# A change to a kernel

A Trainium2 kernel in raw Bass. Each change is traced through the code before it is run; then its result is given, and at the end why.

## The inputs

From the reference program:

~~~python
kernel_name = 'mk_conv_seq_d2_conv_nchw64_24d90a'
~~~

The reference program's inputs, by name, type and shape:

~~~text
x: float32 [8, 64, 256, 256]
L0_conv_qk_w: float32 [128, 64]
L0_conv_qk_b: float32 [128]
L0_conv_v_w: float32 [64, 64]
L0_conv_v_b: float32 [64]
L0_conv_out_w: float32 [64, 64]
L0_conv_out_b: float32 [64]
L0_conv_ms1_w: float32 [32, 64, 3, 3]
L0_conv_ms1_b: float32 [32]
L0_conv_ms2_w: float32 [64, 32]
L0_conv_ms2_b: float32 [64]
L0_conv_se1_w: float32 [4, 64]
L0_conv_se1_b: float32 [4]
L0_conv_se2_w: float32 [64, 4]
L0_conv_se2_b: float32 [64]
L0_conv_ln_g: float32 [64]
L0_conv_ln_b: float32 [64]
L0_conv_fc1_w: float32 [64, 64]
L0_conv_fc1_b: float32 [64]
L0_conv_fc2_w: float32 [64, 64]
L0_conv_fc2_b: float32 [64]
L1_conv_w1: float32 [64, 64, 20, 20]
~~~

## The kernel

This version passes the check below. Parts that the changes do not touch are left out, as marked.

~~~python
from contextlib import ExitStack
import numpy as np
import concourse.bass as bass
from concourse import mybir
F32 = mybir.dt.float32
ALU = mybir.AluOpType
ACT = mybir.ActivationFunctionType
AX_X = mybir.AxisListType.X
B, C, H, W = 8, 64, 256, 256
PAIRS = B // 2
WS = 8
STRIPS = H // WS
WIN = W // WS
HALF = W // 2
PX = WS * W
HID = C // 2
# ... lines 17 to 25 left out
CH = 4
BANK = 512
# ... lines 28 to 36 left out
def shape_constants():
    two_pi = 2 * np.pi
    ident = np.eye(128)
    ang = two_pi * np.outer(np.arange(W), np.arange(M)) / W
# ... lines 41 to 52 left out
    inv = (inv.reshape(64, H) @ blur_matrix(H).T) * (0.5 / (H * W))
    inv = np.concatenate([inv, inv], 0)
    keep = np.r_[0:KEPT_LO, W - KEPT_HI:W]
    c = np.cos(two_pi * np.outer(m, np.arange(W)) / W)
    s = np.sin(two_pi * np.outer(m, np.arange(W)) / W)
    invc = np.zeros((64, 2, W))
    invc[0:M1, 0], invc[32:32 + M1, 0], invc[0:M1, 1], invc[32:32 + M1, 1] = c, -s, -s, -c
    invc = (invc @ blur_matrix(W).T)[:, :, keep]
    center = np.eye(C) - 1.0 / C
    return {
        "k_ident": ident, "k_colb": colb, "k_rowb": rowb.reshape(128, -1), "k_inv": inv,
        "k_invc": invc, "k_center": np.concatenate([center, center], 1), "k_blurc": blur_matrix(C).T,
    }
def conv_layer_then_hartley_kernel(nc, t, out):
    x_pair = t["x"].rearrange("(p a) c h w -> p (a c) h w", a=2)
    blur_b = blur_matrix(B)
    comps = nc.dram_tensor("mode_columns", [PAIRS, H, COMP, 2, 2 * C], F32, kind="Internal").ap()
    top = ExitStack()
    with top:
        def keep_sb(name, shape):
            return top.enter_context(nc.sbuf_tensor(name, shape, F32))
        ident = keep_sb("ident", [128, 128])
        g_w = keep_sb("g_w", [128, 128])
# ... lines 76 to 85 stand in the diff
        fc2_b = keep_sb("fc2_b", [128, 1])
        prepare(nc, t, x_pair, locals())
        main(nc, t, x_pair, comps, locals())
        modes_and_output(nc, t, comps, out, blur_b, locals())
def prepare(nc, t, x_pair, keep):
    with ExitStack() as ctx:
        def sb(name, shape):
            return ctx.enter_context(nc.sbuf_tensor(name, shape, F32))
        def sem(name):
            return ctx.enter_context(nc.semaphore(name))
        ident, g_w, g_b = keep["ident"], keep["g_w"], keep["g_b"]
        val_w_all, val_b_all = keep["val_w_all"], keep["val_b_all"]
        conv_w, conv_b, ms2_w = keep["conv_w"], keep["conv_b"], keep["ms2_w"]
        ffn_w, ffn_b, fc2_w, same_w, fc2_b = (keep[k] for k in ("ffn_w", "ffn_b", "fc2_w", "same_w", "fc2_b"))
        PIECE = 32
        PIECES = H // PIECE
        xs = sb("xs", [128, 2, PIECE * W])
        junk = sb("junk", [128, PIECE * W])
# ... lines 104 to 112 left out
        ms1_raw = sb("ms1_raw", [HID, C * 9])
        conv_t = sb("conv_t", [128, 9, HID])
# ... lines 115 to 138 left out
        pD = ctx.enter_context(nc.psum_tensor("pD", [128, BANK], F32))
        weights_in, zeroed, placed = sem("weights_in"), sem("zeroed"), sem("placed")
        piece_in = [sem("piece_in0"), sem("piece_in1")]
        piece_sum = sem("piece_sum")
        dve, pe, act = sem("dve_step"), sem("pe_step"), sem("act_step")
        def vec(name):
            return t[name].rearrange("(c o) -> c o", o=1)
        loads = [
            (ident[:], t["k_ident"]), (center[:], t["k_center"]),
            (bq[:], vec("qk_b")[0:C]), (vb[:], vec("v_b")), (ob[:], vec("out_b")),
            (ms1_raw[:], t["ms1_w"].rearrange("o c kh kw -> o (c kh kw)")),
# ... lines 150 to 155 left out
        for a in range(2):
            lo, hi = a * C, a * C + C
            loads += [
                (wq2[:, a, :], t["qk_w"][0:C, :]), (wk2[:, a, :], t["qk_w"][C:2 * C, :]),
                (vw2[:, a, :], t["v_w"]), (se2_b[lo:hi, :], vec("se2_b")),
                (se1_t[lo:hi, :], t["se1_w"].rearrange("o c -> c o")),
                (se2_t[:, a, :], t["se2_w"].rearrange("o c -> c o")),
                (fc2b_raw[lo:hi, :], vec("fc2_b")),
            ]
            for par in range(2):
                r = par * C + a * HID
                loads += [(conv_b[r:r + HID, :], vec("ms1_b"))]
        late = []
        for a in range(2):
            for par in range(2):
                r = par * C + a * HID
                late += [(ms2_w[r:r + HID, par, a * C:a * C + C], t["ms2_w"].rearrange("o c -> c o"))]
                late += [(fc2_w[a * C:a * C + C, a, par * C:par * C + C], t["fc2_w"].rearrange("o c -> c o")),
                         (same_w[a * C:a * C + C, a, par * C:par * C + C], t["k_ident"][0:C, 0:C])]
        block = ctx.enter_context(nc.Block())
        @block.sync
        def _(sp):
            for q in range(PAIRS * PIECES):
                if q >= 2:
                    sp.wait_ge(piece_sum, q - 1)
                sp.dma_start(xs[:, q % 2, :], x_pair[q // PIECES, :, (q % PIECES) * PIECE:(q % PIECES + 1) * PIECE, :]
                             .rearrange("c h w -> c (h w)")).then_inc(piece_in[q % 2], 16)
        @block.gpsimd
        def _(pool):
            for dst, src in loads:
# ... lines 186 to 191 left out
        def _(sc):
            for q in range(PAIRS * PIECES):
# ... lines 194 to 196 left out
                sc.activation(junk[:], xs[:, q % 2, :], ACT.Copy,
                              accum_out=sums[:, q // PIECES, q % PIECES:q % PIECES + 1]).then_inc(piece_sum, 1)
            sc.wait_ge(pe, 5)
            sc.activation(hidden[:, 0, :], pC[0:SE, 0:PAIRS], ACT.Relu, bias=se1_b[:], scale=1.0 / (H * W))
            sc.activation(hidden[:, 1, :], pB[0:SE, 0:PAIRS], ACT.Relu, bias=se1_b[:], scale=1.0 / (H * W))\
# ... lines 202 to 206 left out
        def _(v):
# ... lines 208 to 212 left out
            for tile in (conv_w, ms2_w, fc2_w, same_w, ffn_w, g_w):
# ... lines 214 to 216 left out
            v.wait_ge(weights_in, 16 * len(loads))
            link(v.tensor_scalar(fc1_g[:], fc1_t[:], ln_g[:], None, ALU.mult))
            link(v.tensor_copy(ln_b_wide[:], ln_b[:].to_broadcast([C, 128])))
            v.wait_ge(pe, 1)
            for a in range(2):
                s = slice(a * C, a * C + C)
                v.tensor_scalar(g_w[s, s], pA[s, 0:C], SCALE, None, ALU.mult)
            v.tensor_scalar(g_b[:], pA[:, 2 * C:2 * C + 1], SCALE, None, ALU.mult)
# ... lines 225 to 243 stand in the diff
            link(v.tensor_copy(obv_wide[:], obv[:].to_broadcast([C, 128])))
            v.wait_ge(pe, 4)
            link(v.tensor_copy(obv_row[:], pD[:, 256:256 + C]))
            v.wait_ge(piece_sum, PAIRS * PIECES)
            link(v.tensor_reduce(gap[:], sums[:], AX_X, ALU.add))
            v.wait_ge(act, 2)
            link(v.tensor_copy(gate_wide[:], gate[0:C].rearrange("c a p -> c (a p)").unsqueeze(2)
                               .to_broadcast([C, 2 * PAIRS, 128])))
            v.wait_ge(pe, 7)
            link(v.tensor_copy(gate_row[:], pA[:, 0:2 * PAIRS * C].rearrange("q (a p c) -> q a p c", a=2, p=PAIRS)))
            for a in range(2):
                s = slice(a * C, a * C + C)
                v.tensor_tensor(val_w_all[s, :, s], gate_row[s, a], vw_plain[s, :].unsqueeze(1)
                                .to_broadcast([C, PAIRS, C]), ALU.mult)
                link(v.tensor_tensor(val_b_all[:, :, s], gate_row[:, a], obv_row[:].unsqueeze(1)
                                     .to_broadcast([128, PAIRS, C]), ALU.mult))
                link(v.tensor_tensor(val_b_all[:, :, s], val_b_all[:, :, s], ms2b_row[:].unsqueeze(1)
                                     .to_broadcast([128, PAIRS, C]), ALU.add))
        @block.tensor
        def _(p):
            def mm(o, l, r, last=False):
                i = p.matmul(o, l, r, start=True, stop=True)
                if last:
                    i.then_inc(pe, 1)
            p.wait_ge(weights_in, 16 * len(loads))
            mm(pA[:, 0:C], wq2[:].rearrange("o a c -> o (a c)"), wk2[:, 0, :])
            mm(pA[:, 2 * C:2 * C + 1], wk2[:].rearrange("o a c -> o (a c)"), bq[:], True)
            raw = ms1_raw[:].rearrange("o (c k) -> o k c", k=9)
            for k in range(9):
                for a in range(2):
                    mm(pB[a * C:a * C + C, k * HID:k * HID + HID], raw[:, k, :], ident[0:HID, 0:HID], k == 8 and a == 1)
            p.wait_ge(dve, 2)
            mm(pD[:, 0:C], center[:], fc1_g[:])
            mm(pD[:, C:2 * C], ln_b_wide[:], fc1_t[:])
            mm(pD[:, 2 * C:3 * C], vw2[:].rearrange("o a c -> o (a c)"), ow_t[:])
            mm(pD[0:C, 3 * C:3 * C + 1], ow_t[:], vb[:], True)
            p.wait_ge(dve, 5)
            mm(pD[:, 256:256 + C], obv_wide[:], ident[0:C, 0:C], True)
            p.wait_ge(dve, 7)
            for a in range(2):
                s = slice(a * C, a * C + C)
                mm((pC, pB)[a][0:SE, 0:PAIRS], se1_t[s, :], gap[s, :], a == 1)
            p.wait_ge(act, 1)
            mm(pC[:, 16:16 + 2 * PAIRS], se2_t[:].rearrange("o a c -> o (a c)"),
               hidden[:].rearrange("c a p -> c (a p)"), True)
            p.wait_ge(dve, 8)
            for i in range(2 * PAIRS):
                mm(pA[:, i * C:i * C + C], gate_wide[:, i, :], ident[0:C, 0:C], i == 2 * PAIRS - 1)
def main(nc, t, x_pair, comps, keep):
    with ExitStack() as ctx:
        def sb(name, shape):
            return ctx.enter_context(nc.sbuf_tensor(name, shape, F32))
        def ps(name):
            return ctx.enter_context(nc.psum_tensor(name, [128, BANK], F32))
        def sem(name):
            return ctx.enter_context(nc.semaphore(name))
        def sems(name, n):
            return [sem(f"{name}{i}") for i in range(n)]
# ... lines 302 to 317 stand in the diff
        hid = sb("hid", [128, 2, 4, HALF])
        x1 = sb("x1", [128, WS, W])
        ff = sb("ff", [128, TILES, 256])
        act_h = sb("act_h", [128, TILES, 128])
        stats = sb("stats", [128, TILES, 2, 6])
        dmean = sb("dmean", [128, TILES, 2])
        msum = sb("msum", [128, TILES, 2])
        dsq = sb("dsq", [128, TILES, 2])
        vare = sb("vare", [128, TILES, 2])
        rstd = sb("rstd", [128, TILES, 2])
        minus_half = sb("minus_half", [128, TILES, 2])
        colb = sb("colb", [128, 2, COMP])
        zs = sb("zs", [128, 2, BANK])
        proj = [ps("proj0"), ps("proj1")]
        wide = [ps("wide0"), ps("wide1")]
        acc = [ps("acc0"), ps("acc1")]
        scr = [ps("scr0"), ps("scr1")]
        x_in = sems("x_in", 2)
# ... lines 336 to 376 stand in the diff
                with sp.Fori(0, STRIPS // 2 - 1) as i:
                    for j in range(2):
                        s = sp.snap(i * 2 + (1 + j))
                        load(pair, s, sp.snap(n0 + s), (1 + j) % 2)
                load(pair, STRIPS - 1, sp.snap(n0 + (STRIPS - 1)), 1, last=True)
        @block.gpsimd
        def _(pool):
            pool.memset(minus_half[:], -0.5)
            def attention(n1):
                for j in range(CH):
                    pool.wait_ge(s_rec[j], n1)
                    pool.tensor_tensor(prob[:, j], prob[:, j], rden[:, j].unsqueeze(2).to_broadcast([128, 8, 64]),
                                       ALU.mult).then_inc(s_nrm[j], 1)
# ... lines 390 to 398 stand in the diff
                    attention(n0)
                    with eng.Fori(0, STRIPS // 2 - 1) as i:
                        for j in range(2):
                            n1 = eng.snap(n0 + i * 2 + (1 + j))
                            attention(n1)
                            feed_forward(eng.snap(n1 - 1))
                    last = eng.snap(n0 + (STRIPS - 1))
                    attention(last)
# ... lines 407 to 410 left out
        def _(sc):
            def attention(n1):
                relu(n1, 0)
                for j in range(CH):
                    sc.wait_ge(g_ps[j], n1)
                    sc.activation(g[:, 8 * j:8 * j + 8].rearrange("c k w -> c (k w)"), proj[j % 2][:],
                                  ACT.Identity, bias=g_b[:]).then_inc(g_sb[j], 1)
                for j in range(CH):
                    sc.wait_ge(s_sub[j], n1)
                    sc.activation(prob[:, j], prob[:, j], ACT.Exp).then_inc(s_exp[j], 1)
                relu(n1, 1)
            def relu(n1, q):
                sc.wait_ge(c_ps[q], n1)
                sc.activation(hid[:, q], wide[q][:].rearrange("c (r w) -> c r w", r=4), ACT.Relu,
                              bias=conv_b[:]).then_inc(c_sb[q], 1)
# ... lines 426 to 441 stand in the diff
                    if r == 0:
                        sc.wait_ge(z_out, m32)
                    sc.activation(zs[0:COMP, r, :], wide[r][0:COMP, :], ACT.Identity)
                    sc.activation(zs[64:64 + COMP, r, :], wide[r][64:64 + COMP, :], ACT.Identity).then_inc(z_sb[r], 1)
            def store(pair, s, m1):
                sc.wait_ge(z_sb[0], m1 + 1)
                sc.wait_ge(z_sb[1], m1 + 1)
                for part in range(2):
                    sc.dma_start(zv[pair, s, part], zs[64 * part:64 * part + COMP].rearrange(
                        "k g (r c) -> k (g r) c", r=4)).then_inc(z_out, 16)
            def whole(pair, s, m1):
                gelu(m1)
                components(m1, sc.snap(m1 * 32))
                store(pair, s, m1)
            sc.sem_inc(z_out, 32)
            sc.sem_inc(z_sb[0], 1)
            sc.sem_inc(z_sb[1], 1)
            with sc.Fori(0, PAIRS) as pair:
                n0 = sc.snap(pair * STRIPS + 1)
                attention(n0)
                transposed(n0)
                with sc.Fori(0, STRIPS // 2 - 1) as i:
                    for j in range(2):
                        s = sc.snap(i * 2 + (1 + j))
                        n1 = sc.snap(n0 + s)
                        m1 = sc.snap(n1 - 1)
                        attention(n1)
                        token_major(m1)
                        transposed(n1)
                        whole(pair, sc.snap(s - 1), m1)
                last = sc.snap(n0 + (STRIPS - 1))
                before = sc.snap(last - 1)
                attention(last)
                token_major(before)
                transposed(last)
                whole(pair, STRIPS - 2, before)
                token_major(last)
                whole(pair, STRIPS - 1, last)
            sc.wait_ge(z_out, 32 * (PAIRS * STRIPS + 1))
# ... lines 481 to 488 stand in the diff
                    v.tensor_tensor(val[:, j], proj[j % 2][:].rearrange("c (r w) -> c r w", r=4),
                                    val_b[:].unsqueeze(1).to_broadcast([128, 4, 128]), ALU.add).then_inc(v_sb[j], 1)
            def softmax(n1):
                for j in range(CH):
                    scores = scr[j % 2][:].rearrange("c (r w) -> c r w", r=8)
                    v.wait_ge(s_ps[j], n1)
                    v.tensor_reduce(mx[:, j], scores, AX_X, ALU.max).then_inc(s_max[j], 1)
                    v.wait_ge(s_max[j], n1)
                    v.tensor_tensor(prob[:, j], scores, mx[:, j].unsqueeze(2).to_broadcast([128, 8, 64]),
                                    ALU.subtract).then_inc(s_sub[j], 1)
                for j in range(CH):
                    v.wait_ge(s_exp[j], n1)
# ... lines 501 to 507 stand in the diff
                        for a in range(2):
                            st = v.bn_stats(stats[:, tl, a, :], ff[:, tl, a * C:a * C + C])
                st.then_inc(stat_ok, 1)
                v.wait_ge(stat_ok, m1)
                v.tensor_tensor(dmean[:], stats[:, :, :, 1], stats[:, :, :, 4], ALU.subtract).then_inc(dm_ok, 1)
                v.tensor_tensor(msum[:], stats[:, :, :, 2], stats[:, :, :, 5], ALU.add).then_inc(dm_ok, 1)
                v.wait_ge(dm_ok, m1 + m1)
                v.scalar_tensor_tensor(out=dsq[:], in0=dmean[:], scalar=0.25, in1=dmean[:], op0=ALU.mult,
                                       op1=ALU.mult).then_inc(q_ok, 1)
                v.tensor_scalar(msum[:], msum[:], 1.0 / C, LN_EPS, ALU.mult, ALU.add).then_inc(ve_ok, 1)
# ... lines 518 to 570 stand in the diff
                return p.matmul(o, l, r, start=start, stop=stop, skip_group_check=True)
            def project(n1):
                for j in range(CH):
                    if j >= 2:
                        p.wait_ge(g_sb[j - 2], n1)
                    p.wait_ge(xw_sb[j], n1)
                    mm(proj[j % 2][:], g_w[:], xw[:, 8 * j:8 * j + 8].rearrange("c k w -> c (k w)")).then_inc(g_ps[j], 1)
                for j in range(CH):
                    if j < 2:
# ... lines 580 to 609 stand in the diff
                    p.wait_ge(s_nrm[j], n1)
                    if j < 2:
                        p.wait_ge(v_sb[j + 2], n1)
                    else:
                        p.wait_ge(t_sb[j - 2], n1)
                    for k in range(4):
# ... lines 616 to 654 stand in the diff
                for r in range(2):
                    for e in range(2):
                        tl = slice(8 * r + e, 8 * r + 8, 2)
# ... lines 658 to 665 stand in the diff
                scores(n1)
                p.wait_ge(z_sb[1], z1)
# ... lines 668 to 679 stand in the diff
                with p.Fori(0, STRIPS // 2 - 1) as i:
# ... lines 681 to 693 stand in the diff
                p.wait_ge(z_sb[0], last)
                p.wait_ge(z_sb[1], last)
                token_major(last, last)
                components(last)
def modes_and_output(nc, t, comps, out, blur_b, keep):
    with ExitStack() as ctx:
        def sb(name, shape):
            return ctx.enter_context(nc.sbuf_tensor(name, shape, F32))
        def sem(name):
            return ctx.enter_context(nc.semaphore(name))
# ... lines 704 to 708 left out
        consts = sem("tail_consts")
        with ExitStack() as c2:
# ... lines 711 to 716 left out
            def _(sp):
                sp.dma_start(rowb[:].rearrange("p a b c d -> p (a b c d)"), t["k_rowb"]).then_inc(consts, 16)
                with sp.Fori(0, PAIRS) as pair:
                    sp.wait_ge(d_ps, pair + 1)
                    for half in range(2):
                        sp.dma_start(comp_in[half][:], comps[pair, half * 128:half * 128 + 128])\
                            .then_inc(loaded[half], 16)
            @block.tensor
            def _(p):
                p.sem_inc(d_ps, 1)
                p.wait_ge(consts, 16)
                with p.Fori(0, PAIRS) as pair:
                    n1 = p.snap(pair + 1)
# ... lines 730 to 749 left out
            def _(v):
                v.sem_inc(d_sb, 1)
                v.sem_inc(u_sb, 1)
                with v.Fori(0, PAIRS) as pair:
                    n1 = v.snap(pair + 1)
# ... lines 755 to 760 left out
                    for a in range(2):
                        at = v.snap(pair * 2 + a)
                        src = banks[2 + a][:, 0:MM].rearrange("c (i j) -> c i j", i=M)
                        dst = xx[:, :, :, bass.ds(at, 1)].rearrange("c i j o -> c i (j o)")
                        v.tensor_copy(dst[0:C], src[0:C])
                        for di, si in ((slice(0, 1), slice(0, 1)), (slice(1, M), slice(M - 1, 0, -1))):
                            for dj, sj in ((slice(0, 1), slice(0, 1)), (slice(1, M), slice(M - 1, 0, -1))):
# ... lines 768 to 772 left out
        with ExitStack() as c2:
            def sb2(name, shape):
                return c2.enter_context(nc.sbuf_tensor(name, shape, F32))
            def sem2(name):
                return c2.enter_context(nc.semaphore(name))
# ... lines 778 to 786 left out
            def _(sp):
                for i in range(M):
                    if i >= 2:
                        sp.wait_ge(w_ok, i - 1)
                    for lo in (0, C):
                        sp.dma_start(wa[i % 2][lo:lo + C], w1[:, :, i, :]).then_inc(w_in[i % 2], 16)
                        sp.dma_start(wn[i % 2][lo:lo + C], w1[:, :, (M - i) % M, :]).then_inc(w_in[i % 2], 16)
            @block.vector
            def _(v):
# ... lines 796 to 803 left out
                v.tensor_scalar(xx[:, 0, 0, :], xx[:, 0, 0, :], fc2_b[:], None, ALU.add).then_inc(bias_ok, 1)
                for i in range(M):
# ... lines 806 to 809 left out
                    v.scalar_tensor_tensor(out=wm[k][:, :, 0:1], in0=wn[k][:, :, 0:1], scalar=sign[:],
                                           in1=wa[k][:, :, 0:1], op0=ALU.mult, op1=ALU.add)
                    v.scalar_tensor_tensor(out=wm[k][:, :, 1:M], in0=wn[k][:, :, M - 1:0:-1], scalar=sign[:],
                                           in1=wa[k][:, :, 1:M], op0=ALU.mult, op1=ALU.add).then_inc(w_ok, 1)
# ... lines 814 to 817 left out
                for s in range(B):
                    if s:
                        v.wait_ge(blur_pass, s)
                    for b in range(B):
# ... lines 822 to 824 left out
                        elif blur_b[b, s] != 0.0:
                            last = v.scalar_tensor_tensor(out=dst, in0=src, scalar=float(blur_b[b, s]), in1=dst,
                                                          op0=ALU.mult, op1=ALU.add)
# ... lines 828 to 839 left out
        with ExitStack() as c2:
            def sb2(name, shape):
                return c2.enter_context(nc.sbuf_tensor(name, shape, F32))
            def sem2(name):
                return c2.enter_context(nc.semaphore(name))
# ... lines 845 to 857 left out
            waited = sem2("waited_tail")
            y_sb, t_ps, t_sb = sem2("y_sb"), sem2("t_ps"), sem2("t_sb")
# ... lines 860 to 874 left out
            def _(sp):
                for dst, src in ((blurc[:], t["k_blurc"]), (inv[:], t["k_inv"]), (invc[:], t["k_invc"])):
                    sp.dma_start(dst, src).then_inc(tail_in, 16)
                with sp.Fori(0, B) as b:
                    n16 = sp.snap(b * GROUPS + 2)
                    for g in range(GROUPS):
                        for hh in range(2):
                            sp.wait_ge(o_sb[hh], n16 + g)
# ... lines 883 to 885 left out
                for hh in range(2):
                    for slot in range(DEEP):
                        sp.wait_ge(stored[hh][slot], 16 * (B * GROUPS // DEEP + 1))
            @block.vector
            def _(v):
# ... lines 891 to 895 left out
                v.sem_inc(o_sb[1], 1)
                for slot in range(DEEP):
                    v.sem_inc(stored[1][slot], 16)
                v.wait_ge(clear, 1)
                with v.Fori(0, B) as b:
                    n1 = v.snap(b + 1)
                    n16 = v.snap(b * GROUPS + 1)
                    v.tensor_copy(ycur[:], yblur[:, bass.ds(b, 1)].rearrange("c o i j -> c (o i) j")).then_inc(y_sb, 1)
                    for c in range(3):
# ... lines 905 to 908 left out
                        last.then_inc(t_sb, 1)
# ... lines 910 to 912 left out
            def _(sc):
                def copy(dst, src):
                    return sc.activation(dst, src, ACT.Identity)
                sc.sem_inc(o_sb[0], 1)
                for slot in range(DEEP):
                    sc.sem_inc(stored[0][slot], 16)
# ... lines 919 to 928 left out
            def _(p):
                p.wait_ge(tail_in, 48)
                p.wait_ge(clear, 1)
                with p.Fori(0, B) as b:
# ... lines 933 to 935 left out
                    p.sem_inc(waited, 1)
                    for c in range(3):
                        if c == 2:
                            p.wait_ge(t_sb, b * 3 + 1)
                            p.sem_inc(waited, 1)
# ... lines 941 to 945 left out
                    p.wait_ge(t_sb, b * 3 + 3)
                    p.sem_inc(waited, 1)
# ... lines 948 to 986 left out
~~~

## The check

Each version is built for the chip and then run in the instruction-level simulator with its race detector on. The run must end, and the outputs must be finite and agree with the reference within bounds. A version can fail by a data race, a semaphore race, a deadlock, NaN or inf, wrong values, a read of memory that it has not written, or a refusal by the build. The simulator fills memory that was never written with NaN and refuses most reads of bytes that still belong to an earlier tile.

## Change 1, to the kernel above

~~~diff
--- before.py
+++ after.py
@@ -76,10 +76,10 @@
         g_b = keep_sb("g_b", [128, 1])
         val_w_all = keep_sb("val_w_all", [128, PAIRS, 128])
         val_b_all = keep_sb("val_b_all", [128, PAIRS, 128])
-        conv_w = keep_sb("conv_w", [128, 12, 128])
+        conv_w = keep_sb("conv_w", [128, 2, 2, 3, HID])
         conv_b = keep_sb("conv_b", [128, 1])
         ms2_w = keep_sb("ms2_w", [128, 2, 128])
-        ffn_w = keep_sb("ffn_w", [128, 256])
+        ffn_w = keep_sb("ffn_w", [128, 128])
         ffn_b = keep_sb("ffn_b", [128, 128])
         fc2_w = keep_sb("fc2_w", [128, 2, 128])
         same_w = keep_sb("same_w", [128, 2, 128])
@@ -225,19 +225,13 @@
             v.tensor_scalar(fc2_b[:], fc2b_raw[:], float(H * W), None, ALU.mult)
             v.wait_ge(pe, 2)
             link(v.tensor_copy(conv_t[:], pB[:, 0:9 * HID].rearrange("c (k o) -> c k o", k=9)))
+            for rp, par, pr, kh in ((1, 0, 0, 0), (0, 0, 1, 1), (1, 0, 1, 2), (0, 1, 0, 0), (1, 1, 0, 1), (0, 1, 1, 2)):
+                s = slice(rp * C, rp * C + C)
+                v.tensor_copy(conv_w[s, par, pr], conv_t[s, 3 * kh:3 * kh + 3, :])
+            v.wait_ge(pe, 3)
             for a in range(2):
                 s = slice(a * C, a * C + C)
-                for par in range(2):
-                    for r in range(4):
-                        kh = r - par
-                        if 0 <= kh < 3:
-                            o = par * C + a * HID
-                            v.tensor_copy(conv_w[s, 3 * r:3 * r + 3, o:o + HID], conv_t[s, 3 * kh:3 * kh + 3, :])
-            v.wait_ge(pe, 3)
-            v.tensor_copy(ffn_w[:, 0:128], ident[:])
-            for a in range(2):
-                s = slice(a * C, a * C + C)
-                v.tensor_copy(ffn_w[s, 128 + a * C:128 + a * C + C], pD[s, 0:C])
+                v.tensor_copy(ffn_w[s, s], pD[s, 0:C])
                 v.tensor_tensor(ffn_b[:, s], pD[:, C:2 * C], fc1b_row[:], ALU.add)
             v.tensor_copy(vw_plain[:], pD[:, 2 * C:3 * C])
             link(v.tensor_tensor(obv[:], pD[0:C, 3 * C:3 * C + 1], ob[:], ALU.add))
@@ -302,16 +296,19 @@
         g_w, g_b, conv_w, conv_b, ms2_w = (keep[k] for k in ("g_w", "g_b", "conv_w", "conv_b", "ms2_w"))
         ffn_w, ffn_b, ident = keep["ffn_w"], keep["ffn_b"], keep["ident"]
         val_w_all, val_b_all = keep["val_w_all"], keep["val_b_all"]
+        IN = 7 * 16
         TILES = PX // 128
-        xt = [sb(f"xt{i}", [128, WS + 2, W + 2]) for i in range(2)]
-        zrow = sb("zrow", [128, W])
+        xt = [sb(f"xt{i}", [128, WS, W]) for i in range(2)]
+        xs = [sb(f"xs{i}", [128, 2, WS // 2 + 2, W + 2]) for i in range(2)]
+        zrow = sb("zrow", [128, 2, W])
         val_w = sb("val_w", [128, 128])
         val_b = sb("val_b", [128, 128])
         g = sb("g", [128, WIN, WS * WS])
         xw = sb("xw", [128, WIN, WS * WS])
+        xz = sb("xz", [128, WIN, 2, WS * WS])
         val = sb("val", [128, CH, 4, 128])
         prob = sb("prob", [128, CH, 8, 64])
-        probT = sb("probT", [128, CH, 4, 128])
+        probT = sb("probT", [128, CH, 4, 2, 128])
         mx = sb("mx", [128, CH, 8])
         den = sb("den", [128, CH, 8])
         rden = sb("rden", [128, CH, 8])
@@ -336,41 +333,49 @@
         consts_in, pads = sem("consts_in"), sem("pads")
         waited = sem("waited")
         pair_w = sem("pair_w")
-        xw_sb = sems("xw_sb", CH)
+        xw_sb, xz_sb = sems("xw_sb", CH), sems("xz_sb", CH)
         g_ps, g_sb = sems("g_ps", CH), sems("g_sb", CH)
         v_ps, v_sb = sems("v_ps", CH), sems("v_sb", CH)
         c_ps, c_sb = sems("c_ps", 2), sems("c_sb", 2)
         s_ps, s_max, s_sub = sems("s_ps", CH), sems("s_max", CH), sems("s_sub", CH)
         s_exp, s_sum, s_rec, s_nrm = sems("s_exp", CH), sems("s_sum", CH), sems("s_rec", CH), sems("s_nrm", CH)
         t_ps, t_sb = sems("t_ps", CH), sems("t_sb", CH)
-        a_ps, x1_sb = sems("a_ps", 2), sems("x1_sb", 2)
+        a_ps, x1_sb = sems("a_ps", CH), sems("x1_sb", CH)
         f_ps, f_sb = sems("f_ps", TILES // 2), sems("f_sb", TILES // 2)
         stat_ok, dm_ok, q_ok, ve_ok, var_ok = sem("stat_ok"), sem("dm_ok"), sem("q_ok"), sem("ve_ok"), sem("var_ok")
         rstd_ok = sem("rstd_ok")
-        hmul, hbias, hact = sem("hmul"), sem("hbias"), sem("hact")
+        hmul, hbias, hact = sem("hmul"), sems("hbias", 2), sem("hact")
         z_ps, z_sb = sems("z_ps", 2), sems("z_sb", 2)
         z_out = sem("z_out")
+        x_rows = t["x"].rearrange("b c (k r) w -> b r c k w", r=2)
+        x_images = t["x"].rearrange("(p a) c h w -> p c a h w", a=2)
         zv = comps.rearrange("p (s r) k m c -> p s m k r c", r=WS)
         block = ctx.enter_context(nc.Block())
         @block.sync
         def _(sp):
             sp.dma_start(colb[:], t["k_colb"]).then_inc(consts_in, 16)
-            sp.wait_ge(pads, 2)
+            sp.wait_ge(pads, 4)
             def load(pair, s, n1, par, first=False, last=False):
-                tile = xt[par]
-                sp.wait_ge(x1_sb[1], n1)
+                sp.wait_ge(x1_sb[CH - 1], n1)
                 r0 = s * WS
+                sp.dma_start(xt[par][:], x_pair[pair, :, bass.ds(r0, WS), :]).then_inc(x_in[par], 16)
+                for a in range(2):
+                    own = x_rows[pair * 2 + a]
+                    sp.dma_start(xs[par][0:C, a, 1:5, 1:W + 1], own[0, :, bass.ds(s * 4, 4), :])\
+                        .then_inc(x_in[par], 16)
+                    sp.dma_start(xs[par][C:128, a, 1:5, 1:W + 1], own[1, :, bass.ds(s * 4, 4), :])\
+                        .then_inc(x_in[par], 16)
+                above, below = xs[par][C:128, :, 0, 1:W + 1], xs[par][0:C, :, 5, 1:W + 1]
                 if first:
-                    sp.dma_start(tile[:, 0, 1:W + 1], zrow[:]).then_inc(x_in[par], 16)
+                    sp.dma_start(above, zrow[C:128]).then_inc(x_in[par], 16)
                 else:
-                    sp.dma_start(tile[:, 0, 1:W + 1], x_pair[pair, :, bass.ds(r0 - 1, 1), :]
-                                 .rearrange("c h w -> c (h w)")).then_inc(x_in[par], 16)
-                sp.dma_start(tile[:, 1:WS + 1, 1:W + 1], x_pair[pair, :, bass.ds(r0, WS), :]).then_inc(x_in[par], 16)
+                    sp.dma_start(above, x_images[pair, :, :, bass.ds(r0 - 1, 1), :].rearrange("c a h w -> c a (h w)"))\
+                        .then_inc(x_in[par], 16)
                 if last:
-                    sp.dma_start(tile[:, WS + 1, 1:W + 1], zrow[:]).then_inc(x_in[par], 16)
+                    sp.dma_start(below, zrow[0:C]).then_inc(x_in[par], 16)
                 else:
-                    sp.dma_start(tile[:, WS + 1, 1:W + 1], x_pair[pair, :, bass.ds(r0 + WS, 1), :]
-                                 .rearrange("c h w -> c (h w)")).then_inc(x_in[par], 16)
+                    sp.dma_start(below, x_images[pair, :, :, bass.ds(r0 + WS, 1), :].rearrange("c a h w -> c a (h w)"))\
+                        .then_inc(x_in[par], 16)
             with sp.Fori(0, PAIRS) as pair:
                 n0 = sp.snap(pair * STRIPS + 1)
                 load(pair, 0, n0, 0, first=True)
@@ -390,9 +395,6 @@
             def feed_forward(m1):
                 pool.wait_ge(var_ok, m1)
                 pool.tensor_tensor(rstd[:], vare[:], minus_half[:], ALU.pow).then_inc(rstd_ok, 1)
-                pool.wait_ge(hmul, m1)
-                pool.tensor_tensor(act_h[:], act_h[:], ffn_b[:].unsqueeze(1).to_broadcast([128, TILES, 128]),
-                                   ALU.add).then_inc(hbias, 1)
             def strips(eng):
                 with eng.Fori(0, PAIRS) as pair:
                     n0 = eng.snap(pair * STRIPS + 1)
@@ -426,16 +428,22 @@
             def transposed(n1):
                 for j in range(CH):
                     sc.wait_ge(t_ps[j], n1)
-                    sc.activation(probT[:, j], proj[j % 2][:].rearrange("c (r w) -> c r w", r=4),
-                                  ACT.Identity).then_inc(t_sb[j], 1)
+                    for e in range(2):
+                        rows = slice(64 * e, 64 * e + 64)
+                        last = sc.activation(probT[rows, j, :, :, rows],
+                                             proj[j % 2][rows].rearrange("c (r o w) -> c r o w", r=4, o=2), ACT.Identity)
+                    last.then_inc(t_sb[j], 1)
             def token_major(m1):
                 for k in range(TILES // 2):
                     sc.wait_ge(f_ps[k], m1)
                     sc.activation(ff[:, 2 * k:2 * k + 2, :], scr[k % 2][:].rearrange("c (r w) -> c r w", r=2),
                                   ACT.Identity).then_inc(f_sb[k], 1)
             def gelu(m1):
-                sc.wait_ge(hbias, m1)
-                sc.activation(act_h[:], act_h[:], ACT.Gelu_apprx_tanh).then_inc(hact, 1)
+                for k in range(2):
+                    tl = slice(k * TILES // 2, (k + 1) * TILES // 2)
+                    sc.wait_ge(hbias[k], m1)
+                    last = sc.activation(act_h[:, tl], act_h[:, tl], ACT.Gelu_apprx_tanh)
+                last.then_inc(hact, 1)
             def components(m1, m32):
                 for r in range(2):
                     sc.wait_ge(z_ps[r], m1)
@@ -481,8 +489,13 @@
         @block.vector
         def _(v):
             v.memset(zrow[:], 0.0).then_inc(pads, 1)
-            v.memset(xt[0][:, :, 0:W + 2:W + 1], 0.0)
-            v.memset(xt[1][:, :, 0:W + 2:W + 1], 0.0).then_inc(pads, 1)
+            for par in range(2):
+                v.memset(xs[par][:, :, :, 0:W + 2:W + 1], 0.0)
+                v.memset(xs[par][0:C, :, 0, 1:W + 1], 0.0)
+                v.memset(xs[par][C:128, :, 5, 1:W + 1], 0.0).then_inc(pads, 1)
+            v.memset(xz[:], 0.0)
+            v.memset(probT[:], 0.0).then_inc(pads, 1)
+            v.wait_ge(pads, 4)
             def values(n1):
                 for j in range(CH):
                     v.wait_ge(v_ps[j], n1)
@@ -501,7 +514,15 @@
                     v.tensor_reduce(den[:, j], prob[:, j], AX_X, ALU.add).then_inc(s_sum[j], 1)
                     v.wait_ge(s_sum[j], n1)
                     v.reciprocal(rden[:, j], den[:, j]).then_inc(s_rec[j], 1)
-            def layer_norm(m1):
+            def with_layer_norm(n1, m1, par):
+                statistics(m1)
+                scaled(m1)
+                residual(n1, par, (0, 1))
+                biased(m1, 0)
+                residual(n1, par, (2,))
+                biased(m1, 1)
+                residual(n1, par, (3,))
+            def statistics(m1):
                 for k in range(TILES // 2):
                     v.wait_ge(f_sb[k], m1)
                     for tl in (2 * k, 2 * k + 1):
@@ -518,53 +539,62 @@
                 v.wait_ge(q_ok, m1)
                 v.wait_ge(ve_ok, m1)
                 v.tensor_tensor(vare[:], dsq[:], msum[:], ALU.add).then_inc(var_ok, 1)
+            def scaled(m1):
                 v.wait_ge(rstd_ok, m1)
                 v.tensor_tensor(act_h[:].rearrange("p t (a c) -> p (t a) c", a=2),
                                 ff[:, :, 128:256].rearrange("p t (a c) -> p t a c", a=2),
                                 rstd[:].unsqueeze(3).to_broadcast([128, TILES, 2, C]), ALU.mult).then_inc(hmul, 1)
-            def residual(n1, par):
-                for q in range(2):
-                    v.wait_ge(a_ps[q], n1)
-                    for odd in range(2):
-                        def at(tile, pad):
-                            c0 = pad + q * HALF
-                            return tile[:, pad:pad + WS, c0:c0 + HALF].rearrange(
-                                "c h (k o w) -> c h k o w", o=2, w=WS)[:, :, :, odd, :]
-                        r = v.tensor_tensor(at(x1, 0), acc[odd][:].rearrange("c (h k w) -> c h k w", h=WS, w=WS),
-                                            at(xt[par], 1), ALU.add)
-                    r.then_inc(x1_sb[q], 1)
-            def reorder(n1, u48, par):
-                v.wait_ge(x_in[par], u48)
+            def biased(m1, k):
+                tl = slice(k * TILES // 2, (k + 1) * TILES // 2)
+                v.wait_ge(hmul, m1)
+                v.tensor_tensor(act_h[:, tl], act_h[:, tl], ffn_b[:].unsqueeze(1).to_broadcast([128, TILES // 2, 128]),
+                                ALU.add).then_inc(hbias[k], 1)
+            def residual(n1, par, chunks):
+                for j in chunks:
+                    v.wait_ge(a_ps[j], n1)
+                    at = slice(64 * j, 64 * j + 64)
+                    v.tensor_tensor(x1[:, :, at], acc[j % 2][:].rearrange("c (h w) -> c h w", h=WS),
+                                    xt[par][:, :, at], ALU.add).then_inc(x1_sb[j], 1)
+            def reorder(n1, loads, par):
+                v.wait_ge(x_in[par], loads)
+                def windows(rows, j):
+                    return xt[par][rows, :, 64 * j:64 * j + 64].rearrange("c h (k w) -> c k h w", w=WS)
                 for j in range(CH):
                     v.tensor_copy(xw[:, 8 * j:8 * j + 8].rearrange("c k (h w) -> c k h w", w=WS),
-                                  xt[par][:, 1:1 + WS, 1 + j * 64:65 + j * 64].rearrange("c h (k w) -> c k h w", w=WS))\
-                        .then_inc(xw_sb[j], 1)
-            def attention(n1, u48, par):
-                reorder(n1, u48, par)
+                                  windows(slice(0, 128), j)).then_inc(xw_sb[j], 1)
+                for j in range(CH):
+                    for a in range(2):
+                        rows = slice(a * C, a * C + C)
+                        last = v.tensor_copy(xz[rows, 8 * j:8 * j + 8, a].rearrange("c k (h w) -> c k h w", w=WS),
+                                             windows(rows, j))
+                    last.then_inc(xz_sb[j], 1)
+            def attention(n1, loads, par):
+                reorder(n1, loads, par)
                 values(n1)
                 softmax(n1)
-            v.sem_inc(x1_sb[1], 2)
-            v.sem_inc(x1_sb[0], 2)
+            for j in range(CH):
+                v.sem_inc(x1_sb[j], 2)
             with v.Fori(0, PAIRS) as pair:
                 n0 = v.snap(pair * STRIPS + 1)
                 v.tensor_copy(val_w[:], val_w_all[:, bass.ds(pair, 1), :].rearrange("c o w -> c (o w)"))
                 v.tensor_copy(val_b[:], val_b_all[:, bass.ds(pair, 1), :].rearrange("c o w -> c (o w)"))\
                     .then_inc(pair_w, 1)
                 v.wait_ge(pair_w, pair + 1)
-                u0 = v.snap(pair * (48 * STRIPS // 2) + 48)
+                u0 = v.snap(pair * (IN * STRIPS // 2) + IN)
                 attention(n0, u0, 0)
-                residual(n0, 0)
+                residual(n0, 0, range(CH))
                 with v.Fori(0, STRIPS // 2 - 1) as i:
                     for j in range(2):
                         n1 = v.snap(n0 + i * 2 + (1 + j))
-                        attention(n1, v.snap(u0 + i * 48 + 48 * j), (1 + j) % 2)
-                        layer_norm(v.snap(n1 - 1))
-                        residual(n1, (1 + j) % 2)
+                        attention(n1, v.snap(u0 + i * IN + IN * j), (1 + j) % 2)
+                        with_layer_norm(n1, v.snap(n1 - 1), (1 + j) % 2)
                 last = v.snap(n0 + (STRIPS - 1))
-                attention(last, v.snap(u0 + 48 * (STRIPS // 2 - 1)), 1)
-                layer_norm(v.snap(last - 1))
-                residual(last, 1)
-                layer_norm(last)
+                attention(last, v.snap(u0 + IN * (STRIPS // 2 - 1)), 1)
+                with_layer_norm(last, v.snap(last - 1), 1)
+                statistics(last)
+                scaled(last)
+                biased(last, 0)
+                biased(last, 1)
         @block.tensor
         def _(p):
             def mm(o, l, r, start=True, stop=True):
@@ -580,30 +610,37 @@
                         p.wait_ge(g_sb[j + 2], n1)
                     else:
                         p.wait_ge(v_sb[j - 2], n1)
-                    for k in range(4):
-                        w = 8 * j + 2 * k
-                        last = mm(proj[j % 2][:, 128 * k:128 * k + 128],
-                                  xw[:, w:w + 2].rearrange("c k w -> c (k w)"),
-                                  val_w[:])
+                    p.sem_inc(waited, 1)
+                    for m in range(2):
+                        for odd in range(2):
+                            for up in range(2):
+                                k = 2 * m + odd
+                                last = mm(proj[j % 2][64 * up:64 * up + 64, 128 * k:128 * k + 128],
+                                          xw[:, 8 * j + 4 * m + 2 * up + odd], val_w[:])
                     last.then_inc(v_ps[j], 1)
             def convolve(n1, par, q):
-                x = xt[par]
-                for r in range(4):
+                for pr in range(2):
                     for dx in range(3):
-                        last = mm(wide[q][:], conv_w[:, 3 * r + dx, :],
-                                  x[:, r:r + 7:2, dx + q * HALF:dx + q * HALF + HALF],
-                                  r == 0 and dx == 0, r == 3 and dx == 2)
+                        for odd in range(2):
+                            for a in range(2):
+                                k = odd + pr
+                                o = 64 * odd + 32 * a
+                                last = mm(wide[q][o:o + HID, :], conv_w[:, odd, pr, dx, :],
+                                          xs[par][:, a, k:k + 4, dx + q * HALF:dx + q * HALF + HALF],
+                                          pr == 0 and dx == 0, pr == 1 and dx == 2)
                 last.then_inc(c_ps[q], 1)
             def scores(n1):
                 for j in range(CH):
                     p.wait_ge(g_sb[j], n1)
+                    p.wait_ge(xz_sb[j], n1)
                     if j >= 2:
                         p.wait_ge(s_sub[j - 2], n1)
                     p.sem_inc(waited, 1)
-                    for k in range(8):
-                        for a in range(2):
-                            lo = a * C
-                            last = mm(scr[j % 2][lo:lo + C, 64 * k:64 * k + 64], g[lo:lo + C, 8 * j + k], xw[lo:lo + C, 8 * j + k])
+                    for k in range(4):
+                        for odd in range(2):
+                            w = 8 * j + 2 * k + odd
+                            last = mm(scr[j % 2][64 * odd:64 * odd + 64].rearrange(
+                                "q (a k s) -> q a k s", a=2, k=4)[:, :, k, :], g[:, w], xz[:, w])
                     last.then_inc(s_ps[j], 1)
             def transposes(n1):
                 for j in range(CH):
@@ -616,39 +653,43 @@
                         last = p.transpose(proj[j % 2][:, 128 * k:128 * k + 128],
                                            prob[:, j, 2 * k:2 * k + 2, :].rearrange("c k s -> c (k s)"), ident[:])
                     last.then_inc(t_ps[j], 1)
-            def combine(n1, q):
-                if q == 0:
-                    p.wait_ge(c_sb[0], n1)
-                    p.wait_ge(c_sb[1], n1)
-                else:
-                    p.wait_ge(x1_sb[0], n1 + 2)
-                for odd in range(2):
-                    bank = acc[odd][:].rearrange("c (h k w) -> c h k w", h=WS, w=WS)
+            def combine(n1):
+                for j in range(CH):
+                    if j == 0:
+                        p.wait_ge(c_sb[0], n1)
+                        p.wait_ge(c_sb[1], n1)
+                    if j >= 2:
+                        p.wait_ge(x1_sb[j - 2], n1 + 2)
+                    bank = acc[j % 2][:].rearrange("c (h w) -> c h w", h=WS)
                     for par in range(2):
-                        mm(bank[:, par:WS:2], ms2_w[:, par, :],
-                           hid[:, q].rearrange("c r (k o w) -> c r k o w", o=2, w=WS)[:, :, :, odd, :],
+                        mm(bank[:, par:WS:2], ms2_w[:, par, :], hid[:, j // 2, :, 64 * (j % 2):64 * (j % 2) + 64],
                            par == 0, False)
-                for j in (2 * q, 2 * q + 1):
                     p.wait_ge(t_sb[j], n1)
                     p.sem_inc(waited, 1)
-                    for k in range(4):
-                        for odd, a in ((0, 0), (1, 1), (1, 0), (0, 1)):
-                            s, c = slice(odd * 64, odd * 64 + 64), slice(a * C, a * C + C)
-                            bank = acc[odd][:].rearrange("c (h k w) -> c h k w", h=WS, w=WS)
-                            last = mm(bank[c, :, 4 * (j % 2) + k, :], val[s, j, k, c], probT[s, j, k, c],
-                                      False, j % 2 == 1 and k == 3)
-                last.then_inc(a_ps[q], 1)
+                    for m in range(2):
+                        for odd in range(2):
+                            for a in range(2):
+                                c = slice(a * C, a * C + C)
+                                o = acc[j % 2][c].rearrange("c (h m u o w) -> c m o u h w", h=WS, m=2, u=2, o=2)
+                                last = mm(o[:, m, odd], val[:, j, 2 * m + odd, c], probT[:, j, 2 * a + m, odd, :],
+                                          False, m == 1 and odd == 1)
+                    last.then_inc(a_ps[j], 1)
             def token_major(m1, n1):
                 for k in range(TILES // 2):
                     if k == 0:
-                        p.wait_ge(x1_sb[0], m1 + 2)
-                        p.wait_ge(x1_sb[1], m1 + 2)
+                        for j in range(CH):
+                            p.wait_ge(x1_sb[j], m1 + 2)
                     if k < 2:
                         p.wait_ge(s_sub[k + 2], n1)
                     else:
                         p.wait_ge(f_sb[k - 2], m1)
                     for e in range(2):
-                        last = mm(scr[k % 2][:, 256 * e:256 * e + 256], x1[:, k, e * HALF:e * HALF + HALF], ffn_w[:])
+                        p.transpose(scr[k % 2][:, 256 * e:256 * e + 128], x1[:, k, e * HALF:e * HALF + HALF], ident[:])
+                    for e in range(2):
+                        for up in range(2):
+                            q = slice(64 * up, 64 * up + 64)
+                            last = mm(scr[k % 2][q, 256 * e + 128:256 * e + 256],
+                                      x1[:, k, e * HALF + 64 * up:e * HALF + 64 * up + 64], ffn_w[:])
                     last.then_inc(f_ps[k], 1)
             def components(m1):
                 p.wait_ge(hact, m1)
@@ -658,8 +699,8 @@
                         mm(wide[r][0:COMP, :], colb[:, e, :], ff[:, tl, 0:128], e == 0, e == 1)
                         last = mm(wide[r][64:64 + COMP, :], colb[:, e, :], act_h[:, tl, :], e == 0, e == 1)
                     last.then_inc(z_ps[r], 1)
-            def attention(n1, u48, par, z1):
-                p.wait_ge(x_in[par], u48)
+            def attention(n1, loads, par, z1):
+                p.wait_ge(x_in[par], loads)
                 p.wait_ge(z_sb[0], z1)
                 convolve(n1, par, 0)
                 project(n1)
@@ -668,12 +709,12 @@
                 convolve(n1, par, 1)
             def finish(n1):
                 transposes(n1)
-                combine(n1, 0)
-                combine(n1, 1)
+                combine(n1)
             p.wait_ge(consts_in, 16)
+            p.wait_ge(pads, 4)
             with p.Fori(0, PAIRS) as pair:
                 n0 = p.snap(pair * STRIPS + 1)
-                u0 = p.snap(pair * (48 * STRIPS // 2) + 48)
+                u0 = p.snap(pair * (IN * STRIPS // 2) + IN)
                 p.wait_ge(pair_w, pair + 1)
                 attention(n0, u0, 0, n0)
                 finish(n0)
@@ -681,13 +722,13 @@
                     for j in range(2):
                         n1 = p.snap(n0 + i * 2 + (1 + j))
                         m1 = p.snap(n1 - 1)
-                        attention(n1, p.snap(u0 + i * 48 + 48 * j), (1 + j) % 2, m1)
+                        attention(n1, p.snap(u0 + i * IN + IN * j), (1 + j) % 2, m1)
                         token_major(m1, n1)
                         finish(n1)
                         components(m1)
                 last = p.snap(n0 + (STRIPS - 1))
                 before = p.snap(last - 1)
-                attention(last, p.snap(u0 + 48 * (STRIPS // 2 - 1)), 1, before)
+                attention(last, p.snap(u0 + IN * (STRIPS // 2 - 1)), 1, before)
                 token_major(before, last)
                 finish(last)
                 components(before)
~~~

### Trace

1. Hunks in order.
- Keep tiles: `conv_w` becomes [128,2,2,3,HID], `ffn_w` [128,128].
- Prepare, DVE: six `conv_w` copies, `wait_ge(pe, 3)` moved, `ffn_w[s, s]`.
- Main tiles: unpadded `xt`, new `xs0/xs1`, `zrow` [128,2,W], `xz`, larger `probT`.
- Semaphores: `xz_sb`; `a_ps`/`x1_sb` now 4; `hbias` now 2. Loads: 7 DMAs, `pads` 4.
- Pool: the bias add leaves.
- ACT: block-diagonal `probT` writes, gelu in halves.
- DVE: memsets, `with_layer_norm`, `biased`, chunked `residual`, `reorder` with `xz`.
- PE: values, convolve, scores, combine, token_major, start waits, `IN`.

2. Convolution weights. `x_rows` puts even rows on partitions 0-63 and odd rows on 64-127, slots 1..4. Output row 2k with `odd=0`: pr=0 reads slot k, whose odd half is row 2k-1, so kh=0: entry (1,0,0,0). pr=1 reads slot k+1: even row 2k is kh=1 and odd row 2k+1 is kh=2: entries (0,0,1,1), (1,0,1,2). Output row 2k+1: pr=0 reads slot k+1: (0,1,0,0), (1,1,0,1). pr=1 reads slot k+2: even row 2k+2 is kh=2: (0,1,1,2). The two unlisted blocks must be zero; `conv_w` is in the tuple looped over before the copies. That loop's body is left out, but the old blocks needed the same zeros.

3. Could a zero weight meet NaN? Even half slot 0 and odd half slot 5 are memset, as are columns 0 and 257. Slot 0 of the odd half and slot 5 of the even half come from `above`/`below`. The last column slice is 2+128..258, inside 258. Every byte read is written.

4. Does `dve` numbering shift in prepare? No `link` is added or removed, so waits of 2, 5, 7, 8 keep their meaning. `pD[s, 0:C]` is read after `pe` 3, and `ident` is now used directly by the main block.

5. Load counts. xt 1, own rows 4, above 1, below 1: 7*16 = 112 = `IN`. Strip 0: x_in[0] >= 112. Strip 1: x_in[1] >= u0 = 112. Strip 2: x_in[0] >= 224. Strip 31: x_in[1] >= 112+112*15 = 1792. Next pair's u0 = 1904. `load` waits x1_sb[3] >= n1, initial 2, so strip n1-2 on the same buffer is finished; only one batch per semaphore is in flight. That also covers the PE reads of `xs`, because x1_sb[3] follows a_ps[3], which follows c_sb and both convolutions. Source shapes [64,4,256] and [64,2,256] match.

6. `pads`: zrow 1, two xs 2, probT 4th. SP, PE and DVE wait for 4. ACT's first `probT` write follows t_ps from PE, which waited. DVE is strict FIFO, so the last memset's increment follows the earlier ones; the pads wait also orders `xz` memset before its copies.

7. Convolve writes `wide[q][o:o+32]`, o = 0, 32, 64, 96: K=128, M=32, N=512. The Trainium skill's TensorE page permits column starts 0/32/64/96, and its PSUM page makes the first-matmul clear per bank and 32-partition quadrant. Each quadrant starts at pr=0, dx=0, so interleaving loses no sum. Output partition 64*odd+32*a matches `conv_b` and `ms2_w`.
Is a missing `sem_inc(waited)` a concern here? `components` already runs two column tiles straight after `wait_ge(hact, m1)` with constant weights; convolve has the same form, and its weights are constant.

8. Values. Window 8j+4m+2up+odd lands at rows 64*up, slot 2m+odd. Stationary `xw` [128,64], output [64,128]: legal. Waits g_sb[j+2] or v_sb[j-2] still free `proj`.

9. Scores. `xz[:, w]` is [128,2,64], zero where the image differs, so output [64 queries, a, s] holds each image's own product. The view (a k s) gives r = 4a+k. PE waits xz_sb[j] >= n1. `xz` is rewritten next strip only after DVE's softmax waited s_ps for all four j, and `xw` after v_ps.

10. Transposes. Block k holds r = 2k, 2k+1, so a = k//2, m = k%2, row half = up; columns are odd*64+q. ACT writes `probT[rows, j, :, :, rows]`, giving probT[up s, j, 2a+m, odd, up q]; off blocks remain zero from the memset. Only the second of two activations increments; ACT is FIFO.

11. Combine. The `(h m u o w)` view with [:, m, odd] is [64,2,8,8], columns m*32+u*16+o*8+w, window 4m+2u+o: agrees with step 8. Moving `probT[:, j, 2a+m, odd, :]` is 128 columns in (up, h, w) order. Stationary val is [128,64]. Convolution par=0 starts the bank; par=1 overwrites cleared bits; attention adds. `sem_inc(waited)` stands before the tiled products.

12. `acc` reuse. j=2 waits x1_sb[0] >= n1+2: initial 2 plus n1 strips. j=0 of the next strip reuses acc[0] from j=2; `token_major(m1, n1)` already waited all x1_sb >= m1+2. For a new pair, `token_major(last, last)` waited likewise. DVE reads a bank only after a_ps[j], while PE writes the other.

13. Could the new DVE order deadlock? DVE: statistics(m1), scaled, residual 0,1, biased 0, residual 2, biased 1, residual 3. Statistics needs PE token_major and ACT token_major, both before finish/transposed. a_ps[0..1] need no hbias. a_ps[2] needs x1_sb[0], already given; a_ps[3] needs x1_sb[1]. ACT finishes transposed(n1) before gelu, and PE reaches components only after combine. No cycle.

14. With Pool's hmul wait gone, can Pool overwrite `rstd` too early? The next pow waits var_ok m1+1, issued after DVE itself waited hmul m1 in `biased`; scaled has finished its read. `act_h` is rescaled only after f_sb of the next strip, which ACT gives after whole(m1) and its z_ps waits. Gelu half 0 and biased half 1 touch disjoint tiles.

15. token_major. Identity transpose gives [tokens, channels] at 256e..; the 64-column stationary x1 pieces give rows 64*up at 256e+128... . The full-array transposes come first after the waits, and nothing accumulates. DVE overwrites `x1` after all f_sb. `ffn_w` block-diagonal matches the former second half.

16. Space: main adds about 50 KiB to roughly 115 KiB, near 165 KiB in all, clear of 208 KiB. PSUM remains eight banks. Main's semaphores total about 110.

17. No fault found. The riskiest access is the block-diagonal `probT` read over 128 partitions; `v.memset(probT[:], 0.0).then_inc(pads, 1)` with PE's `wait_ge(pads, 4)` and `t_sb[j]` closes it. Residual doubt is the builder's view of column start 96 and of `x_rows[pair * 2 + a]`. A pass is expected.

Verdict before the run: it passes the check (chance of passing: 80 in 100).

### Result

The version passed the check.

## Why change 1 passed

A near version failed with a data race:

~~~text
RaceCondition: Single-core race (core 0)
WRITE(xs0) without proper synchronization with prior op WRITE(xs0) which is DVE instruction #39, but this WRITE is only synchronized with DVE instructions through #37.
Prior Instruction I-1011 : DVE Memset out=[dt.float32@xs0_set:[[3096, 128], [258, 12], [257, 2]]] mode=Const constant=0 
Current Instruction I-1012 : DVE Memset out=[dt.float32@xs0_set:[[3096, 64], [1548, 2], [1, 258]]] mode=Const constant=0 
~~~

From that version to this one:

~~~diff
--- before.py
+++ after.py
@@ -492,6 +492,6 @@
             for par in range(2):
                 v.memset(xs[par][:, :, :, 0:W + 2:W + 1], 0.0)
-                v.memset(xs[par][0:C, :, 0, :], 0.0)
-                v.memset(xs[par][C:128, :, 5, :], 0.0).then_inc(pads, 1)
+                v.memset(xs[par][0:C, :, 0, 1:W + 1], 0.0)
+                v.memset(xs[par][C:128, :, 5, 1:W + 1], 0.0).then_inc(pads, 1)
             v.memset(xz[:], 0.0)
             v.memset(probT[:], 0.0).then_inc(pads, 1)
~~~

The easiest place to break was the new padding of `xs`, set up by three DVE memsets per buffer with no wait between them. `xs[par][:, :, :, 0:W + 2:W + 1]` zeroes columns 0 and 257 in every slot. The next two write `xs[par][0:C, :, 0, 1:W + 1]` and `xs[par][C:128, :, 5, 1:W + 1]`, columns 1 to 256, so no byte is written twice. The near version wrote the full row, `[1, 258]` in the message, over the `[257, 2]` columns of the prior memset. The checker refused that I-1011/I-1012 pair on `xs0`, as synchronised only through DVE #37 while the prior write is #39.

The deciding rule comes from the message: program order on DVE does not order two overlapping writes. Both write zero, so the overlap would leave the same values. The near version was not run on a chip.

The zeros are needed. `convolve` reads slots `k:k + 4` over all 128 partitions, and a zero weight does not cancel NaN. `above` and `below` fill only the other halves of slots 0 and 5, columns 1 to 256. Later users are held by `wait_ge(pads, 4)`: zrow 1, xs 2, probT 1. Loads add 7*16 = 112, which equals `IN`.

The trace in hindsight. The forecast was right. Step 3 came nearest: it proved that every padded byte is written, but never asked whether the three memsets overlap. Step 6 counted `pads` correctly and ordered later users, not the memsets among themselves. Step 17 therefore named `probT` as riskiest and missed the place where the near version failed.

Step 16 is false: "main adds about 50 KiB". The sum is -4256 + 24768 + 1024 + 16384 + 8192 = 46112 bytes, about 45 KiB. Its conclusion that the tiles fit stands.

Step 2 and the block-diagonal `ffn_w` in step 15 rest on a zeroing loop whose body is left out. The pass settles for the simulator the doubts on column start 96 and `x_rows[pair * 2 + a]`. It settles nothing about the chip.

To carry over. When a change pads a buffer with several unwaited memsets on one engine, check that their regions are disjoint down to the corner columns, as well as that together with the loads they cover every byte read. This checker does not take DVE program order as ordering overlapping writes.
